# A change to a kernel

A Trainium2 kernel in raw Bass. Each change is traced through the code before it is run; then its result is given, and at the end why.

## The inputs

From the reference program:

~~~python
kernel_name = 'mk_gnn_ffn_d1_gnn_r32_56d0f5'
~~~

The reference program's inputs, by name, type and shape:

~~~text
x: float32 [3125, 256]
src: int32 [53125]
dst: int32 [53125]
L0_gnn_W1a: float32 [256, 512]
L0_gnn_b1a: float32 [512]
L0_gnn_W1b: float32 [512, 512]
L0_gnn_b1b: float32 [512]
L0_gnn_W2a: float32 [512, 512]
L0_gnn_b2a: float32 [512]
L0_gnn_W2b: float32 [512, 256]
L0_gnn_b2b: float32 [256]
L0_gnn_eps1: float32 []
L0_gnn_eps2: float32 []
L0_ffn_Wg: float32 [256, 8]
L0_ffn_bg: float32 [8]
L0_ffn_W1: float32 [8, 256, 512]
L0_ffn_b1: float32 [8, 512]
L0_ffn_W2: float32 [8, 512, 256]
L0_ffn_b2: float32 [8, 256]
~~~

## The kernel

This version passes the check below. Parts that the changes do not touch are left out, as marked.

~~~python
from contextlib import ExitStack
import concourse.bass as bass
from concourse import mybir
F32 = mybir.dt.float32
F32R = mybir.dt.float32r
F16 = mybir.dt.float16
I32 = mybir.dt.int32
U8 = mybir.dt.uint8
ALU = mybir.AluOpType
ACT = mybir.ActivationFunctionType
AX_X = mybir.AxisListType.X
ds = bass.ds
P = 128
LN_EPS = 1e-5
DT = 16
NB = 8
IG = 7
TB = 4
SG = 5
BW = 4
UB = 3
def gnn_moe_kernel(nc, x, src, dst, W1a, b1a, W1b, b1b, W2a, b2a, W2b, b2b, eps1, eps2,
                   Wg, bg, W1, b1, W2, b2, out):
    N, D = x.shape
    H = W1a.shape[1]
    E = Wg.shape[1]
    EDGES = src.shape[0]
    TILES = -(-N // P)
    FULL = N // P
    TAIL = N - FULL * P
    NP = TILES * P
    KD, KH = D // P, H // P
    CHUNKS = -(-EDGES // P)
    CFULL = EDGES // P
    CTAIL = EDGES - CFULL * P
    CB = -(-CHUNKS // P)
    CLAST = CHUNKS - (CB - 1) * P
    ATILES = NP // DT
    ITEMS = CHUNKS + ATILES - 1
    IGROUPS = -(-ITEMS // (TB * IG)) * TB
    IPAD = IGROUPS * IG
    MC = TILES * DT
    SW = 2 * P
    STRIPS = -(-NP // SW)
    SLAST = NP - (STRIPS - 1) * SW
    BLKS = -(-TILES // BW)
    QG = TILES // SG
    DIRECT = 13
    BLOCKS = -(-(2 * N + E * (P - 1)) // (P * UB)) * UB
    RB = TILES + 1
    BTURNS = BLOCKS // UB
    BTURNS_MIN = -(-2 * N // (P * UB))
    RW = D + 1
    assert H == 512 and D == 256 and E == 8 and TAIL > 0 and CTAIL > 0 and CFULL == CHUNKS - 1
    assert TILES == QG * SG and BLKS * BW - TILES == BW - 1 and SLAST == P and MC <= 512
    assert CB == 4 and CLAST == 32 and ITEMS < IPAD and IGROUPS % TB == 0 and IPAD <= 1024
    assert ATILES % 8 == 0 and NB * 512 == 4096 and IG + 1 == 8 and (SW // DT) % 2 == 0
    with ExitStack() as ctx:
        def sb(name, shape, dt=F32):
            return ctx.enter_context(nc.sbuf_tensor(name, shape, dt))
        def at(off, name, shape, dt=F32):
            off = -(-off // 32) * 32
            with ExitStack() as s_:
                if off:
                    s_.enter_context(nc.sbuf_tensor(f"{name}_below", [P, off], U8))
                return s_.enter_context(nc.sbuf_tensor(name, shape, dt))
        def S(name):
            return ctx.enter_context(nc.semaphore(name))
        a_d = nc.dram_tensor("a_d", [STRIPS, P, TILES, SW], F32).ap()
        g_d = nc.dram_tensor("g_d", [TILES, P, 2 * H], F32).ap()
        rows_d = nc.dram_tensor("rows_d", [(E * RB + 1) * P, RW], F32).ap()
        w2b = sb("w2b", [P, KH, D])
        b2b_all = sb("b2b_all", [P, D])
# ... lines 74 to 82 left out
        before = sb("before", [P, P])
# ... lines 84 to 98 left out
        block_pos = sb("block_pos", [P, 2, BLOCKS])
        block_pos_i = sb("block_pos_i", [P, BLOCKS], I32)
        block_expert_i = sb("block_expert_i", [P, BLOCKS], I32)
        dest = sb("dest", [P, BLOCKS])
        dest_i = sb("dest_i", [P, UB], I32)
        put_before = sb("put_before", [P, BTURNS, UB])
        put_upto = sb("put_upto", [P, BLOCKS], I32)
        XPO = DIRECT * 2 * H * 4
        RING = XPO + TILES * 2 * D * 4
        Z3 = RING + 3 * 2 * SG * SW * 4
        X2 = Z3 + 38912
        assert TILES * 2 * H * 4 <= RING
        o = 0
        pick_m = [at(o + h * IG * MC * 2, f"pick_m{h}", [P, IG, MC], F16) for h in range(TB)]
        pick_s = [at(o + h * IG * P * 2 + TB * IG * MC * 2, f"pick_s{h}", [P, IG, P], F16) for h in range(TB)]
        o += 2 * IG * MC * 2
        edge_k, edge_h, edge_l = (at(o + k * CB * P * 2, f"edge_{c}", [P, CB, P], F16) for k, c in enumerate("khl"))
        o += 3 * CB * P * 2
        from_c = at(o, "from_c", [P, CB, IPAD], F16)
        o += CB * IPAD * 2
        in_c = at(o, "in_c", [P, CB, IPAD], F16)
        o += CB * IPAD * 2
        begun = at(o, "begun", [P, CB, ATILES], F16)
        o += CB * ATILES * 2
        o = max(o, TB * IG * (MC + P) * 2)
        item_h = at(o, "item_h", [P, IPAD], F16)
        o += IPAD * 2 + 16
        col_h = at(o, "col_h", [P, MC], F16)
        o += MC * 2
        ones_h = at(o, "ones_h", [P, 2], F16)
        zero = at(o + 32, "zero", [P, 1])
        o += 64
        item_neg = at(o, "item_neg", [P, IPAD])
        o += IPAD * 4
        key_part = at(o, "key_part", [P, IPAD])
        o += IPAD * 4
        key, src_low = (at(o + k * IPAD * 4, n, [P, IPAD, 2], F16) for k, n in enumerate(("key", "src_low")))
        o += 2 * IPAD * 4
        assert IPAD * 4 % 32 == 0 and o <= XPO
        o = X2 - 18432
        edge_s, edge_d, e1, e2, e3 = (at(o + k * CB * P * 4, n, [P, CB, P], I32)
                                      for k, n in enumerate(("edge_s", "edge_d", "e1", "e2", "e3")))
        o += 5 * CB * P * 4
        next_d = at(o, "next_d", [P, CB], I32)
        chunk_id = at(o + 32, "chunk_id", [P, CB])
        span_c = at(o + 64, "span_c", [P, 3, CB])
        o += 128
        item_row = at(o, "item_row", [P, IPAD])
        o += IPAD * 4
        row_t = at(o, "row_t", [P, IPAD])
        o += IPAD * 4
        assert o <= X2
        o = X2 + 20480
        table = at(o, "table", [P, IGROUPS, IG + 1], I32)
        o += IPAD // IG * (IG + 1) * 4
        ends = at(o, "ends", [P, ATILES // 2], I32)
        o += ATILES * 2
        assert o <= X2 + TILES * D * 4
        strip = at(RING, "strip", [P, 2, TILES, SW], F32R)
        row_i = at(RING, "row_i", [P, IPAD], I32)
        row_ends = at(RING + IPAD * 4, "row_ends", [P, ATILES])
        assert RING + 2 * TILES * SW * 4 <= X2 - 18432
        xp_f = at(XPO, "xp_f", [P, TILES, 2, D])
        xp = at(XPO, "xp", [P, TILES, 2, D], F32R)
        w1a = at(X2, "w1a", [P, KD, H])
        w1b = at(X2 + KD * H * 4, "w1b", [P, KH, H])
        w2a = at(X2 + (KD + KH) * H * 4, "w2a", [P, KH, H])
        ring = at(RING, "ring", [P, 3, 2, SG, SW], F32R)
        aT = at(Z3, "aT", [P, KD, BW * P])
        hT = at(Z3 + 4096, "hT", [P, KH, BW * P])
# ... lines 169 to 205 left out
        psum = ctx.enter_context(nc.psum_tensor("psum", [P, 8 * 512], F32))
        bank = [psum[:, i * 512:(i + 1) * 512] for i in range(8)]
        NWEIGHTS = 13
        edges_in, pad_made, x_in, weights_in, consts = (
            S("edges_in"), S("pad_made"), S("x_in"), S("weights_in"), S("consts"))
        spans_made, cols_made, cols_read, counted, tables_made = (
            S("spans_made"), S("cols_made"), S("cols_read"), S("counted"), S("tables_made"))
        onehots, items_done, bank_free, evac = S("onehots"), S("items_done"), S("bank_free"), S("evac")
# ... lines 214 to 218 left out
        aT_out, up, up_out, mid, mid_out, down, g_hi, g_lo = (
            S("aT_out"), S("up"), S("up_out"), S("mid"), S("mid_out"), S("down"), S("g_hi"), S("g_lo"))
# ... lines 221 to 236 left out
        CP = [P] * (CB - 1) + [CLAST]
        def twice(row):
            return row.rearrange("p (i a) -> p i a", a=1).to_broadcast([P, IPAD, 2])
        def tiles_of(b):
            return range(b * BW, min(b * BW + BW, TILES))
        def width(b):
            return len(tiles_of(b)) * P
        def group_of(L, b, q):
            return (L * BLKS + b) * QG + q
        def after(L, b):
            return (L, b + 1) if b + 1 < BLKS else (L + 1, 0)
        def diag_of(b, q):
            return [t for t in tiles_of(b) if t // SG == q]
# ... lines 250 to 255 left out
        def strips_of(b):
            return range(2 * b, min(2 * b + 2, STRIPS))
        def staged_slot(t):
            return t - DIRECT if DIRECT <= t < FULL else None
        def middle_turns(engine):
            engine.wait_ge(blocks_made, 1)
            return engine.value_load(turns_i[0:1, 0:1], min_val=BTURNS_MIN - 2, max_val=BTURNS - 2)
        block = ctx.enter_context(nc.Block())
        @block.sync
        def _(sp):
            C3 = (CB - 1) * P
            sp.wait_ge(pad_made, 3)
            for to, of in ((edge_d, dst), (edge_s, src)):
                sp.dma_start(to[:, 0:CB - 1, :], of[0:C3 * P].rearrange("(b p e) -> p b e", p=P, e=P)).then_inc(edges_in, 16)
                sp.dma_start(to[0:CLAST - 1, CB - 1, :], of[C3 * P:CFULL * P].rearrange("(p e) -> p e", e=P)).then_inc(edges_in, 16)
                sp.dma_start(to[CLAST - 1:CLAST, CB - 1, 0:CTAIL],
                             of[CFULL * P:EDGES].rearrange("(p e) -> p e", p=1)).then_inc(edges_in, 16)
# ... lines 273 to 296 left out
            def load_group(L, b, q):
                g = group_of(L, b, q)
                if g >= 3:
                    sp.wait_ge(ring_used, g - 2)
                if q == 0:
                    for s in strips_of(b):
                        sp.wait_ge(strip_put[s], 16)
                if width(b) == BW * P:
                    sp.dma_start(ring[:, g % 3, :, :, :].bitcast(F32),
                                 a_d[2 * b:2 * b + 2, :, q * SG:q * SG + SG, :].rearrange("u p s d -> p u s d")).then_inc(ring_in[g % 3], 16)
                else:
                    sp.dma_start(ring[:, g % 3, 0, :, 0:P].bitcast(F32), a_d[2 * b, :, q * SG:q * SG + SG, 0:P]).then_inc(ring_in[g % 3], 16)
            for s in range(STRIPS):
                sp.wait_ge(evac, min((s + 1) * (SW // DT), ATILES) // 2)
                w = SW if s < STRIPS - 1 else SLAST
                sp.dma_start(a_d[s, :, :, 0:w], strip[:, s % 2, :, 0:w].bitcast(F32)).then_inc(strip_put[s], 16)
            for s in range(STRIPS - 2, STRIPS):
                sp.wait_ge(strip_put[s], 16)
            def put_residual(b):
                sp.wait_ge(x2_made, b + 1)
                t0, n = b * BW, len(tiles_of(b))
                if n == BW:
                    sp.dma_start(out[t0 * P:(t0 + n) * P, :].rearrange("(t p) d -> p t d", p=P), xs[:, t0:t0 + n, :]).then_inc(out_put, 16)
                else:
                    sp.dma_start(out[t0 * P:N, :], xs[0:TAIL, t0, :]).then_inc(out_put, 16)
            for L in range(2):
                for b in range(BLKS):
                    for q in range(QG):
                        load_group(L, b, q)
                        if L == 1 and 1 <= b < BLKS - 1 and q == QG - 1:
                            put_residual(b - 1)
                        if (L, b, q) == (1, 0, 2):
# ... lines 329 to 346 left out
            sp.dma_start(b2_all[:, :, :].rearrange("p e d -> p (e d)"),
                         b2.rearrange("e d -> (e d)").rearrange("(a n) -> a n", a=1).to_broadcast([P, E * D])).then_inc(bias2_in, 16)
            def load_block(m, c):
                u = c % UB
                pos = sp.value_load(block_pos_i[0:1, ds(m * UB + c, 1)], min_val=0, max_val=E * RB)
                if c >= UB:
                    sp.wait_ge(bx_turned, m * UB + (c + 1 - UB))
                    sp.wait_ge(dest_made, m * UB + (c + 1 - UB))
                sp.dma_start(xb[:, u, :], rows_d.rearrange("(b p) r -> b p r", p=P)[ds(pos, 1), :, :]
                             .rearrange("b p r -> (b p) r")).then_inc(block_in[u], 16)
            sp.wait_ge(ends_made, 1)
            for e in range(E):
                end = sp.value_load(ends_i[0:1, e:e + 1], min_val=e * RB * P, max_val=e * RB * P + N)
                sp.dma_start(rows_d[ds(end, P), :], fill[:, :]).then_inc(fill_put, 16)
            middle = middle_turns(sp)
            for k in range(2):
# ... lines 363 to 370 left out
        def _(pool):
            f32 = dict(allow_small_or_imprecise_dtypes=True)
            pool.memset(edge_s[0:CLAST, CB - 1, :], 0).then_inc(pad_made, 1)
            pool.memset(edge_d[0:CLAST, CB - 1, :], -1).then_inc(pad_made, 1)
            pool.memset(next_d[:, :], NP - 1).then_inc(pad_made, 1)
            pool.memset(xp_f[:, FULL, 1, :], 0.0).then_inc(pad_made, 1)
            pool.iota(chunk_id[:, :], [[P, CB]], base=0, channel_multiplier=1, **f32).then_inc(consts, 1)
            pool.iota(item_h[:, :], [[1, IPAD]], base=0, channel_multiplier=0, **f32).then_inc(consts, 1)
            pool.memset(ones_h[:, :], 1.0).then_inc(consts, 1)
            pool.memset(zero[:, :], 0.0).then_inc(consts, 1)
            pool.iota(item_neg[:, :], [[-512, IPAD]], base=0, channel_multiplier=0, **f32).then_inc(consts, 1)
            pool.iota(item_row[0:1, :], [[1, IPAD]], base=1, channel_multiplier=0, **f32).then_inc(consts, 1)
            pool.iota(col_h[:, :], [[1, MC]], base=0, channel_multiplier=0, **f32).then_inc(consts, 1)
            pool.memset(ones[:, :], 1.0).then_inc(consts, 1)
            pool.memset(ident[:, :], 0.0).then_inc(consts, 1)
# ... lines 386 to 398 left out
            def norm(t):
                pool.tensor_scalar(xp_f[:, t, 1, :], xp_f[:, t, 1, :], ln[:, 4, t:t + 1], ln[:, 5, t:t + 1],
                                   ALU.mult, ALU.add).then_inc(xn_made, 1)
            def round_x(t):
                pool.wait_ge(xn_made, t + 1)
                pool.tensor_copy(xp[:, t, 0, :], xp_f[:, t, 1, :]).then_inc(xn_hi, 1)
            def split_x(t):
                pool.wait_ge(xn_hi, t + 1)
                pool.tensor_tensor(xp[:, t, 1, :], xp_f[:, t, 1, :], xp[:, t, 0, :].bitcast(F32), ALU.subtract).then_inc(xp_made, 1)
# ... lines 408 to 425 left out
            for b in range(BLKS):
# ... lines 427 to 434 left out
                for j, t in enumerate(tiles_of(b)):
                    r = P if t < FULL else TAIL
                    for c in range(2):
                        pool.indirect_dma_start(rows_d[:, :], bass.IndirectOffsetOnAxis(slot_i[0:r, c, t:t + 1], 0),
                                                rows[0:r, k, j, :], None).then_inc(scattered[k], 16)
            middle = middle_turns(pool)
            pool.wait_ge(out_put, 16 * BLKS)
            def add_rows(u):
                pool.nop(nofuse=True)
                pool.indirect_dma_start(out[:, :], bass.IndirectOffsetOnAxis(dest_i[:, u:u + 1], 0), yb[:, u, :], None,
                                        bounds_check=N - 1, oob_is_err=False,
                                        compute_op=ALU.add).then_inc(block_put[u], 16)
            def other_expert(i, u):
                landed = pool.value_load(put_upto[0:1, ds(i, 1)], min_val=16, max_val=16 * BTURNS)
                pool.wait_ge(block_put[(u - 1) % UB], landed)
# ... lines 450 to 465 left out
        def _(act):
            C3 = (CB - 1) * P
            act.wait_ge(pad_made, 3)
            with nc.allow_non_contiguous_dma(reason="the first target of every chunk"):
                act.dma_start(next_d[:, 0:CB - 1], dst[P:P + C3 * P].rearrange("(b p e) -> p b e", p=P, e=P)[:, :, 0:1]
                              .rearrange("p b e -> p (b e)")).then_inc(edges_in, 16)
                act.dma_start(next_d[0:CLAST - 2, CB - 1:CB], dst[P + C3 * P:CFULL * P].rearrange("(p e) -> p e", e=P)[:, 0:1]).then_inc(edges_in, 16)
                act.dma_start(next_d[CLAST - 2:CLAST - 1, CB - 1:CB],
                              dst[CFULL * P:CFULL * P + 1].rearrange("(p e) -> p e", p=1)).then_inc(edges_in, 16)
            act.wait_ge(cols_made, 3)
            act.copy(src_low[:, :, :], twice(psum[:, 2048:2048 + IPAD])).then_inc(cols_read, 1)
            act.wait_ge(var_made, 1)
            act.activation(ln[:, 1, :], ln[:, 0, :], ACT.Sqrt).then_inc(root_made, 1)
            end_of = [act.alloc_register(f"end_of{k}") for k in range(4)]
            end = act.alloc_register("end")
            def pair(p):
                return psum[:, (p % 4) * 1024:(p % 4) * 1024 + 1024].rearrange("p (t c) -> p t c", t=2)[:, :, 0:MC]
            def clear(p):
                act.copy(pair(p), zero[:, :].rearrange("p (a b) -> p a b", a=1).to_broadcast([P, 2, MC])).then_inc(bank_free, 1)
            act.wait_ge(tables_made, 2)
            act.wait_ge(cols_read, 2)
            for p in range(NB // 2):
                clear(p)
            for p in range(ATILES // 2):
                if p % 4 == 0:
                    act.load(end_of, ends[0:1, p:p + 4])
                s, c = 2 * p // (SW // DT), 2 * p % (SW // DT)
                if c == 0 and s >= 2:
                    act.wait_ge(strip_put[s - 2], 16)
                act.reg_alu(end, end_of[p % 4], 1, ALU.max)
                act.wait_ge(items_done, act.snap(end, min_val=1, max_val=IPAD))
                act.copy(strip[:, s % 2, :, c * DT:(c + 2) * DT].rearrange("p s (t d) -> p t s d", t=2),
                         pair(p).rearrange("p t (s d) -> p t s d", d=DT)).then_inc(evac, 1)
                if p + NB // 2 < ATILES // 2:
                    act.wait_ge(evac, p + 1)
                    clear(p)
            def take_sums(b):
                act.wait_ge(ring_used, group_of(0, b, QG))
                for f in range(KD):
                    act.copy(aT[:, f, 0:width(b)], bank[(b % 2) * KD + f][:, 0:width(b)]).then_inc(aT_out, 1)
            def relus(b, sem, to, bias, done):
                for m in range(KH):
                    act.wait_ge(sem, b * KH + m + 1)
                    act.activation(to[:, m, 0:width(b)], bank[4 + m][:, 0:width(b)], ACT.Relu, bias=bias[:, m:m + 1]).then_inc(done, 1)
            def round_g(b):
                for j, t in enumerate(tiles_of(b)):
                    act.wait_ge(down, t + 1)
                    n = staged_slot(t)
                    if n is None:
                        act.copy(gp[:, t, 0, :], bank[4 + j]).then_inc(g_hi, 1)
                    else:
                        if n >= 2:
                            act.wait_ge(g_put[n % 2], 16 * (n // 2))
                        act.copy(g_st[:, n % 2, 0, :], bank[4 + j]).then_inc(g_hi, 1)
            act.wait_ge(weights_in, 16 * NWEIGHTS)
            for b in range(BLKS):
# ... lines 522 to 525 left out
            def residual(b):
                act.wait_ge(ring_used, group_of(1, b, QG))
                if b:
                    act.wait_ge(w2b_done, b * BW)
                for f in range(KH):
                    act.activation(a2T[:, f, 0:width(b)], bank[(b % 2) * 4 + f][:, 0:width(b)], ACT.Relu,
                                   bias=b2a_c[:, f:f + 1]).then_inc(a2T_out, 1)
            def root(b):
                act.wait_ge(x2_var, b + 1)
                act.activation(ln[:, 1, b * BW:b * BW + len(tiles_of(b))], ln[:, 0, b * BW:b * BW + len(tiles_of(b))],
                               ACT.Sqrt).then_inc(x2_root, 1)
            def take_turned(b):
                n = len(tiles_of(b))
                act.wait_ge(xn2_turned, b + 1)
                for h in range(0, n, 2):
                    k = min(2, n - h)
                    act.copy(gT[:, h:h + k, :, :].rearrange("p j k n -> p (j k n)"),
                             bank[(b % 2) * 4 + 2 + h // 2][:, 0:k * D]).then_inc(xn2_out, 1)
# ... lines 544 to 547 left out
            def take_x(m, c):
                act.wait_ge(bx_turned, m * UB + (c + 1))
                act.copy(xbT[:, :, :], bank[3][:, 0:KD * P].rearrange("p (k n) -> p k n", k=KD)).then_inc(bx_out, 1)
            def gelu(m, c):
                u = c % UB
                e = act.value_load(block_expert_i[0:1, ds(m * UB + c, 1)], min_val=0, max_val=E - 1)
                act.wait_ge(bh, m * UB + (c + 1))
                if c >= UB:
                    act.wait_ge(by, m * UB + (c + 1 - UB))
                act.nop(nofuse=True)
                for k in range(KH):
                    act.activation(hbT[u][:, k, :], bank[u][:, k * P:k * P + P], ACT.Gelu,
                                   bias=b1_c[:, ds(e, 1), k:k + 1].rearrange("p e k -> p (e k)")).then_inc(bg_out, 1)
            middle = middle_turns(act)
            take_x(0, 0)
# ... lines 563 to 575 left out
        def _(pe):
            HALVES = ((0, 512), (512, IPAD - 512))
            pe.wait_ge(consts, 19)
            pe.wait_ge(spans_made, 1)
            for o_, n in HALVES:
                for b in range(CB):
                    mm = pe.matmul(psum[0:1, 3072 + o_:3072 + o_ + n], ones_h[0:CP[b], 0:1], from_c[0:CP[b], b, o_:o_ + n],
                                   start=(b == 0), stop=(b == CB - 1))
            for b in range(CB):
                mm = pe.matmul(psum[0:1, 3072 + IPAD:3072 + IPAD + ATILES], ones_h[0:CP[b], 0:1], begun[0:CP[b], b, :],
                               start=(b == 0), stop=(b == CB - 1))
            mm.then_inc(counted, 1)
            pe.wait_ge(spans_made, 2)
            for k, of in enumerate((edge_h, edge_k, edge_l)):
                for o_, n in HALVES:
                    for b in range(CB):
                        mm = pe.matmul(psum[:, k * 1024 + o_:k * 1024 + o_ + n], of[0:CP[b], b, :], in_c[0:CP[b], b, o_:o_ + n],
                                       start=(b == 0), stop=(b == CB - 1))
                mm.then_inc(cols_made, 1)
            reg = [pe.alloc_register(f"item{k}") for k in range(IG + 1)]
            turn = pe.alloc_register("turn")
            pe.wait_ge(tables_made, 2)
            with pe.Fori(0, IGROUPS // TB) as n:
                for h in range(TB):
                    for k in range(0, IG + 1, 4):
                        pe.load(reg[k:k + 4], table[0:1, ds(n * TB + h, 1), k:k + 4].rearrange("p g k -> p (g k)"))
                    pe.reg_alu(turn, reg[IG], 1, ALU.max)
                    pe.wait_ge(bank_free, pe.snap(turn, min_val=1, max_val=ATILES // 2))
                    pe.wait_ge(onehots, n * TB + (h + 1))
                    for k in range(IG):
                        off = pe.snap(reg[k], min_val=0, max_val=(NB - 1) * 512)
                        pe.matmul(psum[:, ds(off, MC)], pick_s[h][:, k, :], pick_m[h][:, k, :], start=False, stop=False,
                                  skip_group_check=True).then_inc(items_done, 1)
            def sums(L, b, q):
                g, w, pieces = group_of(L, b, q), width(b), (xp, gp)[L]
                F = (KD, KH)[L]
                base = ((b % 2) * KD, (b % 2) * 4)[L]
                pe.wait_ge(ring_in[g % 3], 16 * (g // 3 + 1))
                if diag_of(b, q):
                    pe.wait_ge(diag_made, diag_upto[L, b, q])
                for s in range(q * SG, q * SG + SG):
                    mine = s in tiles_of(b)
                    for k in range(2):
                        for f in range(F):
                            last = s == TILES - 1 and k == 1
                            to, of = bank[base + f], pieces[:, s, k, f * P:f * P + P]
                            moving = (ring[:, g % 3, :, s % SG, :] if w == BW * P else ring[:, g % 3, 0, s % SG, 0:P])
                            mm = pe.matmul(to[:, 0:w], of, moving, start=(s == 0 and k == 0), stop=last and not mine)
                            if mine:
                                j = s - b * BW
                                mm = pe.matmul(to[:, j * P:j * P + P], of, diag_lo[:, (L * BLKS + b) % 2, j, :], start=False, stop=last)
                mm.then_inc(ring_used, 1)
            def up_product(b):
                pe.wait_ge(aT_out, (b + 1) * KD)
                pe.wait_ge(g_lo, b * BW)
                for m in range(KH):
                    for k in range(KD):
                        mm = pe.matmul(bank[4 + m][:, 0:width(b)], w1a[:, k, m * P:m * P + P], aT[:, k, 0:width(b)],
                                       start=(k == 0), stop=(k == KD - 1))
                    mm.then_inc(up, 1)
            def mid_product(b):
                pe.wait_ge(up_out, (b + 1) * KH)
                for m in range(KH):
                    for k in range(KH):
                        mm = pe.matmul(bank[4 + m][:, 0:width(b)], w1b[:, k, m * P:m * P + P], hT[:, k, 0:width(b)],
                                       start=(k == 0), stop=(k == KH - 1))
                    mm.then_inc(mid, 1)
            def down_product(b, js):
                pe.wait_ge(mid_out, (b + 1) * KH)
                for j in js:
                    if b * BW + j >= TILES:
                        continue
                    for k in range(KH):
                        mm = pe.matmul(bank[4 + j], h2T[:, k, j * P:j * P + P], w2a[:, k, :], start=(k == 0), stop=(k == KH - 1))
                    mm.then_inc(down, 1)
            pe.wait_ge(evac, ATILES // 2)
            pe.wait_ge(xp_made, TILES)
            pe.wait_ge(weights_in, 16 * NWEIGHTS)
            for q in range(QG):
                sums(0, 0, q)
            for b in range(BLKS):
                L, nb = after(0, b)
# ... lines 658 to 678 left out
            def out_product(b):
                pe.wait_ge(a2T_out, (b + 1) * KH)
                for j, t in enumerate(tiles_of(b)):
                    for k in range(KH):
                        mm = pe.matmul(bank[(b % 2) * 4 + j // 2][:, (j % 2) * D:(j % 2) * D + D], a2T[:, k, j * P:j * P + P],
                                       w2b[:, k, :], start=(k == 0), stop=(k == KH - 1))
                    mm.then_inc(w2b_done, 1)
            def turn_rows(b):
                pe.wait_ge(xn2_made, b + 1)
                for j, t in enumerate(tiles_of(b)):
                    for k in range(KD):
                        mm = pe.transpose(bank[(b % 2) * 4 + 2 + j // 2][:, (j % 2) * D + k * P:(j % 2) * D + k * P + P],
                                          rows[:, b % 2, j, k * P:k * P + P], ident[:, :])
                mm.then_inc(xn2_turned, 1)
            def gate(b):
                n = len(tiles_of(b))
                pe.wait_ge(xn2_out, min((b + 1) * 2, 2 * BLKS - 1))
                for j in range(n):
                    for k in range(KD):
                        mm = pe.matmul(bank[(b % 2) * 4][:, j * E:j * E + E], gT[:, j, k, :], wg[:, k, :],
                                       start=(k == 0), stop=(k == KD - 1))
                mm.then_inc(gate_sum, 1)
            def place(b):
                pe.wait_ge(picked, b + 1)
                n = len(tiles_of(b))
                chosen = either[:, b * BW:b * BW + n, :].rearrange("p t e -> p (t e)")
                to = bank[(b % 2) * 4 + 1]
                pe.matmul(to[:, 0:n * E], before[:, :], chosen, start=True, stop=True)
                pe.matmul(to[:, BW * E:BW * E + n * E], ones[:, :], chosen, start=True, stop=True).then_inc(placed, 1)
# ... lines 708 to 732 left out
            def turn_x(m, c):
                u = c % UB
                pe.wait_ge(block_in[u], m * 16 + (c // UB + 1) * 16)
                for k in range(KD):
                    mm = pe.transpose(bank[3][:, k * P:k * P + P], xb[:, u, k * P:k * P + P], ident[:, :])
                mm.then_inc(bx_turned, 1)
            def first_product(m, c):
                u = c % UB
                pe.wait_ge(bx_out, m * UB + (c + 1))
                pe.wait_ge(w_copied, m * UB + (c + 1))
                if c >= UB:
                    pe.wait_ge(bg_out, m * (UB * KH) + (c + 1 - UB) * KH)
                for q in range(KH):
                    for k in range(KD):
                        mm = pe.matmul(bank[u][:, q * P:q * P + P], w_now[u][:, k, q * P:q * P + P], xbT[:, k, :],
                                       start=(k == 0), stop=(k == KD - 1))
                mm.then_inc(bh, 1)
            def second_product(m, c):
                u = c % UB
                e = pe.value_load(block_expert_i[0:1, ds(m * UB + c, 1)], min_val=0, max_val=E - 1)
                if c >= UB:
                    pe.wait_ge(by_out, m * UB + (c + 1 - UB))
                for k in range(KH):
                    pe.wait_ge(bg_out, m * (UB * KH) + (c * KH + k + 1))
                    mm = pe.matmul(bank[5 + u][:, 0:D], hbT[u][:, k, :], we2[:, ds(e, 1), k, :].rearrange("p e n -> p (e n)"),
                                   start=(k == 0), stop=(k == KH - 1))
                mm.then_inc(by, 1)
            def step(m, c):
                first_product(m, c + 1)
                turn_x(m, c + 2)
                second_product(m, c)
# ... lines 764 to 778 left out
        def _(v):
            made = [0]
            def then(ins):
                made[0] += 1
                ins.then_inc(dve, 1)
                v.wait_ge(dve, made[0])
            v.wait_ge(edges_in, 16 * 9)
            v.wait_ge(consts, 7)
            v.tensor_scalar(e1[:, 0:CB - 1, :], edge_d[:, 0:CB - 1, :], 4, None, ALU.arith_shift_right)
            v.tensor_scalar(e1[0:CLAST, CB - 1, :], edge_d[0:CLAST, CB - 1, :], 4, None, ALU.arith_shift_right)
            then(v.tensor_scalar(next_d[:, :], next_d[:, :], 4, None, ALU.arith_shift_right))
            first_, start_, end_ = (span_c[:, k, :] for k in range(3))
            for b in range(CB):
                r = slice(0, CP[b])
                v.tensor_copy(first_[r, b:b + 1], e1[r, b, 0:1])
                v.tensor_tensor(start_[r, b:b + 1], e1[r, b, 0:1], chunk_id[r, b:b + 1], ALU.add)
            then(v.tensor_tensor(end_, next_d[:, :], chunk_id[:, :], ALU.add))
            v.memset(first_[0:1, 0:1], 0.0)
            then(v.memset(start_[0:1, 0:1], 0.0))
            for b in range(CB):
                r = slice(0, CP[b])
                v.tensor_scalar(from_c[r, b, :], item_h[r, :], start_[r, b:b + 1], None, ALU.is_ge)
                ins = v.tensor_scalar(begun[r, b, :], item_h[r, 0:ATILES], first_[r, b:b + 1], None, ALU.is_ge)
            then(ins)
            v.tensor_copy(key_part[0:1, 0:1], item_neg[0:1, 0:1]).then_inc(spans_made, 1)
            for b in range(CB):
                r = slice(0, CP[b])
                v.scalar_tensor_tensor(out=in_c[r, b, :], in0=item_h[r, :], scalar=end_[r, b:b + 1], in1=from_c[r, b, :],
                                       op0=ALU.is_le, op1=ALU.mult)
            for b0, b1, n in ((0, CB - 1, P), (CB - 1, CB, CLAST)):
                bs, r = slice(b0, b1), slice(0, n)
                v.tensor_tensor(edge_h[r, bs, :], e1[r, bs, :],
                                chunk_id[r, bs].rearrange("p (b e) -> p b e", e=1).to_broadcast([n, b1 - b0, P]), ALU.add)
                v.tensor_scalar(e2[r, bs, :], edge_s[r, bs, :], 127, None, ALU.bitwise_and)
                v.tensor_scalar(e3[r, bs, :], edge_s[r, bs, :], 7, 4, ALU.arith_shift_right, ALU.logical_shift_left)
                then(v.tensor_scalar(edge_d[r, bs, :], edge_d[r, bs, :], DT - 1, None, ALU.bitwise_and))
                v.tensor_copy(edge_l[r, bs, :], e2[r, bs, :])
                ins = v.tensor_tensor(edge_k[r, bs, :], e3[r, bs, :], edge_d[r, bs, :], ALU.add)
            ins.then_inc(spans_made, 1)
            v.wait_ge(counted, 1)
            one = slice(0, 1)
            then(v.tensor_tensor(row_t[one, :], item_row[one, :], psum[one, 3072:3072 + IPAD], ALU.subtract))
            then(v.tensor_scalar(row_t[one, :], row_t[one, :], float(ATILES - 1), None, ALU.min))
            then(v.tensor_copy(row_i[one, :], row_t[one, :]))
            v.tensor_scalar(table[one, :, 0:IG], row_i[one, :].rearrange("p (g k) -> p g k", k=IG), NB - 1, 9,
                            ALU.bitwise_and, ALU.logical_shift_left)
            last_t = row_i[one, :].rearrange("p (g k) -> p g k", k=IG)[:, :, IG - 1:IG]
            then(v.tensor_scalar(table[one, :, IG:IG + 1], last_t, 1, None, ALU.arith_shift_right))
            v.tensor_scalar(table[one, :, IG:IG + 1], table[one, :, IG:IG + 1], 1, None, ALU.add).then_inc(tables_made, 1)
            then(v.tensor_tensor(row_ends[one, :], psum[one, 3072 + IPAD:3072 + IPAD + ATILES], item_row[one, 0:ATILES], ALU.add))
            odd = row_ends[one, :].rearrange("p (k t) -> p k t", t=2)[:, :, 1]
            then(v.tensor_scalar(ends[one, :], odd, -1.0, None, ALU.add))
            v.memset(ends[one, ATILES // 2 - 1:ATILES // 2], IPAD).then_inc(tables_made, 1)
            v.wait_ge(cols_made, 2)
            then(v.scalar_tensor_tensor(out=key_part[:, :], in0=psum[:, 0:IPAD], scalar=512.0, in1=item_neg[:, :],
                                        op0=ALU.mult, op1=ALU.add))
            then(v.tensor_tensor(key_part[:, :], key_part[:, :], psum[:, 1024:1024 + IPAD], ALU.add))
            v.tensor_scalar(key[:, :, :], twice(key_part[:, :]), -512.0, 512.0, ALU.max, ALU.min).then_inc(cols_read, 1)
            def rstd_of(lo, hi, roots, n_roots, made_sem):
                veps, root, rec, quo, rstd = (ln[:, k, lo:hi] for k in range(5))
# ... lines 839 to 842 left out
                then(v.tensor_tensor(veps, st[2], st[5], ALU.add))
                v.tensor_scalar(mean, mean, 0.5, None, ALU.mult)
                then(v.tensor_scalar(half_gap, half_gap, 0.5, None, ALU.mult))
                v.tensor_scalar(veps, veps, 1.0 / D, LN_EPS, ALU.mult, ALU.add)
                then(v.tensor_tensor(half_gap, half_gap, half_gap, ALU.mult))
# ... lines 848 to 861 left out
            def onehot_group(i, h):
                def tables(to, of, n):
                    return v.tensor_tensor(to[h][:, :, :].rearrange("p k (c a) -> p k c a", a=2),
                                           of[:, ds(i, IG), :].rearrange("p k (c a) -> p k c a", c=1).to_broadcast([P, IG, n // 2, 2]),
                                           col_h[:, 0:n].rearrange("p (k c a) -> p k c a", k=1, a=2).to_broadcast([P, IG, n // 2, 2]),
                                           ALU.is_equal)
                tables(pick_s, src_low, P)
                tables(pick_m, key, MC).then_inc(onehots, 1)
            v.wait_ge(consts, 19)
            v.wait_ge(cols_read, 2)
            for h in range(TB):
                onehot_group(h * IG, h)
            with v.Fori(1, IGROUPS // TB) as n:
                for h in range(TB):
                    v.wait_ge(items_done, n * (TB * IG) + (h - TB + 1) * IG)
                    onehot_group(n * (TB * IG) + h * IG, h)
            v.wait_ge(weights_in, 16 * NWEIGHTS)
# ... lines 879 to 892 left out
            def rest_of_g(b):
                for j, t in enumerate(tiles_of(b)):
                    n = staged_slot(t)
                    v.wait_ge(g_hi, t + 1)
                    hi, lo = ((gp[:, t, k, :] for k in range(2)) if n is None else (g_st[:, n % 2, k, :] for k in range(2)))
                    v.tensor_tensor(lo, bank[4 + j], hi.bitcast(F32), ALU.subtract).then_inc(g_lo, 1)
# ... lines 899 to 914 left out
            def add_residual(b):
                if b == 0:
                    v.wait_ge(xs_biased, 1)
                for j, t in enumerate(tiles_of(b)):
                    if j % 2 == 0:
                        v.wait_ge(w2b_done, min(t + 2, TILES))
                    ins = v.tensor_tensor(xs[:, t, :], xs[:, t, :], bank[(b % 2) * 4 + j // 2][:, (j % 2) * D:(j % 2) * D + D], ALU.add)
                ins.then_inc(x2_made, 1)
                v.wait_ge(x2_made, b + 1)
# ... lines 924 to 936 left out
            def pick_block(b):
# ... lines 938 to 956 left out
                if b == BLKS - 1:
                    then(v.tensor_tensor(either[:, ts, :], first[:, ts, :], second[:, ts, :], ALU.add))
                    v.tensor_scalar(either[:, FULL, :], either[:, FULL, :], real[:, :], None, ALU.mult).then_inc(picked, 1)
                else:
                    v.tensor_tensor(either[:, ts, :], first[:, ts, :], second[:, ts, :], ALU.add).then_inc(picked, 1)
# ... lines 962 to 1030 left out
            then(v.scalar_tensor_tensor(out=block_pos[:, 1, :], in0=block_row[:, :], scalar=1.0 / P, in1=block_pos[:, 0, :],
                                        op0=ALU.mult, op1=ALU.add))
            v.tensor_scalar(block_pos_i[:, :], block_pos[:, 1, :], float(E * RB), None, ALU.min).then_inc(blocks_made, 1)
            v.wait_ge(blocks_made, 1)
            def prepare(m, c):
                i, u = m * UB + c, c % UB
                v.wait_ge(block_in[u], m * 16 + (c // UB + 1) * 16)
                v.tensor_copy(dest[:, ds(i, 1)], xb[:, u, D:D + 1]).then_inc(dest_made, 1)
                e = v.value_load(block_expert_i[0:1, ds(i, 1)], min_val=0, max_val=E - 1)
                if c >= UB:
                    v.wait_ge(bh, m * UB + (c + 1 - UB))
                v.tensor_copy(w_now[u][:, :, :], we1[:, ds(e, 1), :, :].rearrange("p e k n -> p (e k) n")).then_inc(w_copied, 1)
            def take_y(m, c):
                i, u = m * UB + c, c % UB
                e = v.value_load(block_expert_i[0:1, ds(i, 1)], min_val=0, max_val=E - 1)
                v.wait_ge(dest_made, m * UB + (c + 1))
                if c >= UB:
                    v.wait_ge(block_put[u], m * 16 + (c // UB) * 16)
                v.tensor_copy(dest_i[:, u:u + 1], dest[:, ds(i, 1)])
                v.wait_ge(by, m * UB + (c + 1))
                v.tensor_tensor(yb[:, u, :], bank[5 + u][:, 0:D], b2_all[:, ds(e, 1), :].rearrange("p e d -> p (e d)"),
                                ALU.add).then_inc(by_out, 1)
# ... lines 1053 to 1066 left out
_INS = ['x', 'src', 'dst', 'L0_gnn_W1a', 'L0_gnn_b1a', 'L0_gnn_W1b', 'L0_gnn_b1b', 'L0_gnn_W2a', 'L0_gnn_b2a',
        'L0_gnn_W2b', 'L0_gnn_b2b', 'L0_gnn_eps1', 'L0_gnn_eps2', 'L0_ffn_Wg', 'L0_ffn_bg', 'L0_ffn_W1', 'L0_ffn_b1',
        'L0_ffn_W2', 'L0_ffn_b2']
def kernel(**inputs):
# ... lines 1071 to 1076 left out
    for name in _INS:
        a = _np.ascontiguousarray(inputs[name]).reshape(_np.shape(inputs[name]) or (1,))
        arrays[f"in_{name}_dram"] = a
        args.append(nc.dram_tensor(f"in_{name}_dram", a.shape, _mybir.dt.from_np(a.dtype), kind="ExternalInput").ap())
    shape = tuple(inputs["x"].shape)
    args.append(nc.dram_tensor("out_0_dram", shape, _mybir.dt.float32, kind="ExternalOutput").ap())
# ... lines 1083 to 1086 left out
~~~

## The check

Each version is built for the chip and then run in the instruction-level simulator with its race detector on. The run must end, and the outputs must be finite and agree with the reference within bounds. A version can fail by a data race, a semaphore race, a deadlock, NaN or inf, wrong values, a read of memory that it has not written, or a refusal by the build. The simulator fills memory that was never written with NaN and refuses most reads of bytes that still belong to an earlier tile. The race detector takes semaphore waits and drains, with what follows from them, as order. Queue order serves between TensorE's matmuls and transposes, except in the row-tile case below; on another engine it does not order a compute instruction's write after an earlier compute instruction's read, whatever the distance. It also counts as data races, when nothing orders them, two engines on one PSUM bank and 32-partition quadrant, reads included; two matmuls from different row tiles of one tiling mode into one bank and quadrant; and two Pool instructions in which different Q7 cores both read or both write the same 16 partitions, the cores being counted from each operand's start partition. A wait on an engine's compute instruction covers its earlier compute instructions. Most reads of SBUF or PSUM bytes last written under another tensor's name are refused, padding included.

## Change 1, to the kernel above

~~~diff
--- before.py
+++ after.py
@@ -12,10 +12,11 @@
 ds = bass.ds
 P = 128
 LN_EPS = 1e-5
-DT = 16
-NB = 8
-IG = 7
-TB = 4
+DT = 8
+SLOT = 256
+QT = 4
+IG = 8
+TB = 3
 SG = 5
 BW = 4
 UB = 3
@@ -40,6 +41,7 @@
     IGROUPS = -(-ITEMS // (TB * IG)) * TB
     IPAD = IGROUPS * IG
     MC = TILES * DT
+    QUADS = ATILES // QT
     SW = 2 * P
     STRIPS = -(-NP // SW)
     SLAST = NP - (STRIPS - 1) * SW
@@ -53,8 +55,8 @@
     RW = D + 1
     assert H == 512 and D == 256 and E == 8 and TAIL > 0 and CTAIL > 0 and CFULL == CHUNKS - 1
     assert TILES == QG * SG and BLKS * BW - TILES == BW - 1 and SLAST == P and MC <= 512
-    assert CB == 4 and CLAST == 32 and ITEMS < IPAD and IGROUPS % TB == 0 and IPAD <= 1024
-    assert ATILES % 8 == 0 and NB * 512 == 4096 and IG + 1 == 8 and (SW // DT) % 2 == 0
+    assert CB == 4 and CLAST == 32 and ITEMS < IPAD and IGROUPS % TB == 0 and IPAD <= 1024 - QUADS
+    assert ATILES % (4 * QT) == 0 and SLOT * 16 == 4096 and MC <= SLOT and (SW // DT) % QT == 0 and DT * QT == 32
     with ExitStack() as ctx:
         def sb(name, shape, dt=F32):
             return ctx.enter_context(nc.sbuf_tensor(name, shape, dt))
@@ -118,8 +120,8 @@
         o += CB * IPAD * 2
         in_c = at(o, "in_c", [P, CB, IPAD], F16)
         o += CB * IPAD * 2
-        begun = at(o, "begun", [P, CB, ATILES], F16)
-        o += CB * ATILES * 2
+        begun = at(o, "begun", [P, CB, QUADS], F16)
+        o += CB * QUADS * 2
         o = max(o, TB * IG * (MC + P) * 2)
         item_h = at(o, "item_h", [P, IPAD], F16)
         o += IPAD * 2 + 16
@@ -150,13 +152,13 @@
         assert o <= X2
         o = X2 + 20480
         table = at(o, "table", [P, IGROUPS, IG + 1], I32)
-        o += IPAD // IG * (IG + 1) * 4
-        ends = at(o, "ends", [P, ATILES // 2], I32)
-        o += ATILES * 2
+        o += -(-IPAD // IG * (IG + 1) * 4 // 32) * 32
+        ends = at(o, "ends", [P, QUADS], I32)
+        o += QUADS * 4
         assert o <= X2 + TILES * D * 4
         strip = at(RING, "strip", [P, 2, TILES, SW], F32R)
         row_i = at(RING, "row_i", [P, IPAD], I32)
-        row_ends = at(RING + IPAD * 4, "row_ends", [P, ATILES])
+        row_ends = at(RING + IPAD * 4, "row_ends", [P, QUADS])
         assert RING + 2 * TILES * SW * 4 <= X2 - 18432
         xp_f = at(XPO, "xp_f", [P, TILES, 2, D])
         xp = at(XPO, "xp", [P, TILES, 2, D], F32R)
@@ -307,7 +309,7 @@
                 else:
                     sp.dma_start(ring[:, g % 3, 0, :, 0:P].bitcast(F32), a_d[2 * b, :, q * SG:q * SG + SG, 0:P]).then_inc(ring_in[g % 3], 16)
             for s in range(STRIPS):
-                sp.wait_ge(evac, min((s + 1) * (SW // DT), ATILES) // 2)
+                sp.wait_ge(evac, min((s + 1) * (SW // DT), ATILES) // QT)
                 w = SW if s < STRIPS - 1 else SLAST
                 sp.dma_start(a_d[s, :, :, 0:w], strip[:, s % 2, :, 0:w].bitcast(F32)).then_inc(strip_put[s], 16)
             for s in range(STRIPS - 2, STRIPS):
@@ -478,27 +480,27 @@
             act.activation(ln[:, 1, :], ln[:, 0, :], ACT.Sqrt).then_inc(root_made, 1)
             end_of = [act.alloc_register(f"end_of{k}") for k in range(4)]
             end = act.alloc_register("end")
-            def pair(p):
-                return psum[:, (p % 4) * 1024:(p % 4) * 1024 + 1024].rearrange("p (t c) -> p t c", t=2)[:, :, 0:MC]
+            def quad(p):
+                return psum[:, (p % 4) * 1024:(p % 4) * 1024 + 1024].rearrange("p (t c) -> p t c", t=QT)[:, :, 0:MC]
             def clear(p):
-                act.copy(pair(p), zero[:, :].rearrange("p (a b) -> p a b", a=1).to_broadcast([P, 2, MC])).then_inc(bank_free, 1)
+                act.copy(quad(p), zero[:, :].rearrange("p (a b) -> p a b", a=1).to_broadcast([P, QT, MC])).then_inc(bank_free, 1)
             act.wait_ge(tables_made, 2)
             act.wait_ge(cols_read, 2)
-            for p in range(NB // 2):
+            for p in range(4):
                 clear(p)
-            for p in range(ATILES // 2):
+            for p in range(QUADS):
                 if p % 4 == 0:
                     act.load(end_of, ends[0:1, p:p + 4])
-                s, c = 2 * p // (SW // DT), 2 * p % (SW // DT)
+                s, c = p // (SW // (DT * QT)), p % (SW // (DT * QT))
                 if c == 0 and s >= 2:
                     act.wait_ge(strip_put[s - 2], 16)
                 act.reg_alu(end, end_of[p % 4], 1, ALU.max)
                 act.wait_ge(items_done, act.snap(end, min_val=1, max_val=IPAD))
-                act.copy(strip[:, s % 2, :, c * DT:(c + 2) * DT].rearrange("p s (t d) -> p t s d", t=2),
-                         pair(p).rearrange("p t (s d) -> p t s d", d=DT)).then_inc(evac, 1)
-                if p + NB // 2 < ATILES // 2:
+                act.copy(strip[:, s % 2, :, c * DT * QT:(c + 1) * DT * QT].rearrange("p s (t d) -> p t s d", t=QT),
+                         quad(p).rearrange("p t (s d) -> p t s d", d=DT)).then_inc(evac, 1)
+                if p + 4 < QUADS:
                     act.wait_ge(evac, p + 1)
-                    clear(p)
+                    clear(p + 4)
             def take_sums(b):
                 act.wait_ge(ring_used, group_of(0, b, QG))
                 for f in range(KD):
@@ -582,7 +584,7 @@
                     mm = pe.matmul(psum[0:1, 3072 + o_:3072 + o_ + n], ones_h[0:CP[b], 0:1], from_c[0:CP[b], b, o_:o_ + n],
                                    start=(b == 0), stop=(b == CB - 1))
             for b in range(CB):
-                mm = pe.matmul(psum[0:1, 3072 + IPAD:3072 + IPAD + ATILES], ones_h[0:CP[b], 0:1], begun[0:CP[b], b, :],
+                mm = pe.matmul(psum[0:1, 3072 + IPAD:3072 + IPAD + QUADS], ones_h[0:CP[b], 0:1], begun[0:CP[b], b, :],
                                start=(b == 0), stop=(b == CB - 1))
             mm.then_inc(counted, 1)
             pe.wait_ge(spans_made, 2)
@@ -598,12 +600,13 @@
             with pe.Fori(0, IGROUPS // TB) as n:
                 for h in range(TB):
                     for k in range(0, IG + 1, 4):
-                        pe.load(reg[k:k + 4], table[0:1, ds(n * TB + h, 1), k:k + 4].rearrange("p g k -> p (g k)"))
+                        m = min(k + 4, IG + 1)
+                        pe.load(reg[k:m], table[0:1, ds(n * TB + h, 1), k:m].rearrange("p g k -> p (g k)"))
                     pe.reg_alu(turn, reg[IG], 1, ALU.max)
-                    pe.wait_ge(bank_free, pe.snap(turn, min_val=1, max_val=ATILES // 2))
+                    pe.wait_ge(bank_free, pe.snap(turn, min_val=1, max_val=QUADS))
                     pe.wait_ge(onehots, n * TB + (h + 1))
                     for k in range(IG):
-                        off = pe.snap(reg[k], min_val=0, max_val=(NB - 1) * 512)
+                        off = pe.snap(reg[k], min_val=0, max_val=4096 - SLOT)
                         pe.matmul(psum[:, ds(off, MC)], pick_s[h][:, k, :], pick_m[h][:, k, :], start=False, stop=False,
                                   skip_group_check=True).then_inc(items_done, 1)
             def sums(L, b, q):
@@ -648,7 +651,7 @@
                     for k in range(KH):
                         mm = pe.matmul(bank[4 + j], h2T[:, k, j * P:j * P + P], w2a[:, k, :], start=(k == 0), stop=(k == KH - 1))
                     mm.then_inc(down, 1)
-            pe.wait_ge(evac, ATILES // 2)
+            pe.wait_ge(evac, QUADS)
             pe.wait_ge(xp_made, TILES)
             pe.wait_ge(weights_in, 16 * NWEIGHTS)
             for q in range(QG):
@@ -784,9 +787,9 @@
                 v.wait_ge(dve, made[0])
             v.wait_ge(edges_in, 16 * 9)
             v.wait_ge(consts, 7)
-            v.tensor_scalar(e1[:, 0:CB - 1, :], edge_d[:, 0:CB - 1, :], 4, None, ALU.arith_shift_right)
-            v.tensor_scalar(e1[0:CLAST, CB - 1, :], edge_d[0:CLAST, CB - 1, :], 4, None, ALU.arith_shift_right)
-            then(v.tensor_scalar(next_d[:, :], next_d[:, :], 4, None, ALU.arith_shift_right))
+            v.tensor_scalar(e1[:, 0:CB - 1, :], edge_d[:, 0:CB - 1, :], 3, None, ALU.arith_shift_right)
+            v.tensor_scalar(e1[0:CLAST, CB - 1, :], edge_d[0:CLAST, CB - 1, :], 3, None, ALU.arith_shift_right)
+            then(v.tensor_scalar(next_d[:, :], next_d[:, :], 3, None, ALU.arith_shift_right))
             first_, start_, end_ = (span_c[:, k, :] for k in range(3))
             for b in range(CB):
                 r = slice(0, CP[b])
@@ -798,7 +801,7 @@
             for b in range(CB):
                 r = slice(0, CP[b])
                 v.tensor_scalar(from_c[r, b, :], item_h[r, :], start_[r, b:b + 1], None, ALU.is_ge)
-                ins = v.tensor_scalar(begun[r, b, :], item_h[r, 0:ATILES], first_[r, b:b + 1], None, ALU.is_ge)
+                ins = v.tensor_scalar(begun[r, b, :], item_h[r, QT - 1:ATILES:QT], first_[r, b:b + 1], None, ALU.is_ge)
             then(ins)
             v.tensor_copy(key_part[0:1, 0:1], item_neg[0:1, 0:1]).then_inc(spans_made, 1)
             for b in range(CB):
@@ -810,7 +813,7 @@
                 v.tensor_tensor(edge_h[r, bs, :], e1[r, bs, :],
                                 chunk_id[r, bs].rearrange("p (b e) -> p b e", e=1).to_broadcast([n, b1 - b0, P]), ALU.add)
                 v.tensor_scalar(e2[r, bs, :], edge_s[r, bs, :], 127, None, ALU.bitwise_and)
-                v.tensor_scalar(e3[r, bs, :], edge_s[r, bs, :], 7, 4, ALU.arith_shift_right, ALU.logical_shift_left)
+                v.tensor_scalar(e3[r, bs, :], edge_s[r, bs, :], 7, 3, ALU.arith_shift_right, ALU.logical_shift_left)
                 then(v.tensor_scalar(edge_d[r, bs, :], edge_d[r, bs, :], DT - 1, None, ALU.bitwise_and))
                 v.tensor_copy(edge_l[r, bs, :], e2[r, bs, :])
                 ins = v.tensor_tensor(edge_k[r, bs, :], e3[r, bs, :], edge_d[r, bs, :], ALU.add)
@@ -820,15 +823,14 @@
             then(v.tensor_tensor(row_t[one, :], item_row[one, :], psum[one, 3072:3072 + IPAD], ALU.subtract))
             then(v.tensor_scalar(row_t[one, :], row_t[one, :], float(ATILES - 1), None, ALU.min))
             then(v.tensor_copy(row_i[one, :], row_t[one, :]))
-            v.tensor_scalar(table[one, :, 0:IG], row_i[one, :].rearrange("p (g k) -> p g k", k=IG), NB - 1, 9,
+            v.tensor_scalar(table[one, :, 0:IG], row_i[one, :].rearrange("p (g k) -> p g k", k=IG), 4096 // SLOT - 1, 8,
                             ALU.bitwise_and, ALU.logical_shift_left)
             last_t = row_i[one, :].rearrange("p (g k) -> p g k", k=IG)[:, :, IG - 1:IG]
-            then(v.tensor_scalar(table[one, :, IG:IG + 1], last_t, 1, None, ALU.arith_shift_right))
+            then(v.tensor_scalar(table[one, :, IG:IG + 1], last_t, 2, None, ALU.arith_shift_right))
             v.tensor_scalar(table[one, :, IG:IG + 1], table[one, :, IG:IG + 1], 1, None, ALU.add).then_inc(tables_made, 1)
-            then(v.tensor_tensor(row_ends[one, :], psum[one, 3072 + IPAD:3072 + IPAD + ATILES], item_row[one, 0:ATILES], ALU.add))
-            odd = row_ends[one, :].rearrange("p (k t) -> p k t", t=2)[:, :, 1]
-            then(v.tensor_scalar(ends[one, :], odd, -1.0, None, ALU.add))
-            v.memset(ends[one, ATILES // 2 - 1:ATILES // 2], IPAD).then_inc(tables_made, 1)
+            then(v.tensor_tensor(row_ends[one, :], psum[one, 3072 + IPAD:3072 + IPAD + QUADS], item_row[one, QT - 1:ATILES:QT], ALU.add))
+            then(v.tensor_scalar(ends[one, :], row_ends[one, :], -1.0, None, ALU.add))
+            v.memset(ends[one, QUADS - 1:QUADS], IPAD).then_inc(tables_made, 1)
             v.wait_ge(cols_made, 2)
             then(v.scalar_tensor_tensor(out=key_part[:, :], in0=psum[:, 0:IPAD], scalar=512.0, in1=item_neg[:, :],
                                         op0=ALU.mult, op1=ALU.add))
~~~

### Trace

**Step 1. Hunks in order.**
- Constants: DT 16→8, IG 7→8, TB 4→3; NB is replaced by SLOT 256 and QT 4.
- QUADS is new; the asserts are rewritten.
- `begun`, `table` and `row_ends` change shape. `o` after `table` is rounded to 32.
- SP: the `evac` wait divides by QT.
- ACT: `pair` becomes `quad`, four 256-column slots over two banks; `bank_free` and `evac` now count quads.
- PE: the `begun` matmul is QUADS wide, 9 registers are loaded per group, offsets reach 3840, and the final `evac` wait is QUADS.
- DVE: shifts by 3, strided `begun`, a new table mask and shift, and `ends` taken directly from `row_ends`.

**Step 2. Sizes.** TILES is a multiple of 5, is 1 mod 4, satisfies the old TILES*16 <= 512, and QG must exceed 2 because of `(L, b, q) == (1, 0, 2)`. So TILES = 25 and NP = 3200. CHUNKS = 3*128+32 = 416. New values: ATILES 400, ITEMS 815, IGROUPS = ceil(815/24)*3 = 102, IPAD 816, MC 200, QUADS 100. The asserts hold: 815 < 816, 816 <= 924, 400 % 16 = 0, 200 <= 256, 32 % 4 = 0.

**Step 3. Is the item to slot mapping right?** `table` holds `(row & 15) << 8`. Row r lands at (r%16)*256, and `quad(r//4)` starts at (r//4 % 4)*1024 with slots of 256, so they agree. Row 399 gives slot 15, offset 3840, and 3840+200 stays in bank 7. No slot crosses a bank. Turn is (row>>2)+1, and clear of quad q makes `bank_free` q+1.

**Step 4. Can PE and ACT meet in one bank, or deadlock?** A quad owns two banks exclusively. ACT reads quad p after `items_done` reaches `ends[p]`. For t = 4p+3 that is chunks begun by t, plus t+1, minus 1, the exact count of items with tile <= t. The strided `item_h[r, 3:400:4]` and `item_row[one, 3:400:4]` each give 100 elements, matching QUADS. PE enters quad p+4 only at `bank_free` p+5, after `clear(p + 4)`, which follows the wait on `evac` p+1. Eight items advance at most seven tiles, hence at most two quads. The group holding the last item of quad p needs at most `bank_free` p+3, while p+4 clears are already done. Middle trip p=50: 54 clears stand, and at most 53 are needed. Last: `ends[99]` = 816 = 102*8 matmuls. No deadlock.

**Step 5. Accumulation bits.** Every matmul in the loop has `start=False`. The earlier counting matmuls leave bits set in some columns and clear in others, for example bank 1 beyond column 304. The Trainium skill's PSUM page says a zero seed is safe either way, and ACT seeds 0. Two slots in one bank do not disturb each other, since nothing in the loop issues `start`. The counting outputs, 3072..3888 then 3888..3988, keep to banks 6 and 7.

**Step 6. One-hot buffers.** DVE writes group g = 3n+h after `items_done` >= (g-2)*8, which is the end of group g-3, the last reader of buffer h. At n=1, h=0 this is 8. Correct.

**Step 7. Edge arithmetic.** Shift 3 and mask 7 match DT 8. `edge_k` = (src>>7)<<3 plus dst&7, below 200. `edge_h` reaches 805, exact in fp16. Pad item 815 has no chunk, so its key clamps to -512 and matches no column.

**Step 8. Upper layouts.** `table` takes 102*9*4 = 3672, rounded to 3680 by the expression; `ends` takes 400. The sum 20480+4080 = 24560 <= 25600. The area from X2-18432 uses 10240+128+6528 = 16896. Both fit. `pe.load` with m = 4, 8, 9 stays inside the nine registers and the nine columns. Its rows are 36 bytes apart; the Trainium skill does not say that register loads want more than element alignment.

**Step 9. Low layout, in bytes.** Do the tensors still sit apart after `at` rounds an offset that `o` itself does not carry?
- Pick area: o = 2*8*200*2 = 6400.
- `edge_*`: 3*1024, o = 9472.
- `from_c`: 6528, o = 16000. `in_c`: o = 22528.
- `begun`: 800, o = 23328. The maximum with 24*328*2 = 15744 leaves 23328, which is 729*32.
- `item_h` at 23328, 1632 bytes. `o += IPAD * 2 + 16` gives 24976, which is 780.5*32.
- `col_h = at(o, ...)`: rounded to 24992. It takes 400 bytes, up to 25392.
- `o += MC * 2` gives 25376, exactly 793*32, so `ones_h` starts at 25376.

Thus `ones_h`, 4 bytes at 25376..25380, lies inside `col_h`, on its elements 192 and 193. The former sizes gave 29568 + 1232 + 16 = 30816 = 963*32, so the 16 was then a rounding pad. Now 1632 is already 51*32, and the 16 breaks the alignment. `zero` at 25408 is clear of `col_h`.

**Step 10. Who writes these bytes last before the read?** Pool issues `pool.memset(ones_h[:, :], 1.0)` first and four instructions later `pool.iota(col_h[:, :], [[1, MC]], ...)`, covering all 200 columns. Both start at partition 0, so each Q7 core overwrites its own 16 partitions in its own order. PE starts with `pe.wait_ge(consts, 19)`, which covers both, then runs `pe.matmul(psum[0:1, 3072 + o_:...], ones_h[0:CP[b], 0:1], from_c[...])`. The stationary bytes were last written under the name `col_h` and hold 192, not 1. The check refuses such a read. Were it allowed, the chunk counts would be 192 times too large and the item rows wrong.

**Step 11. Could another failure come earlier?** The overlapping Pool writes are a write after a write on the same cores of one engine; the stated detector rules name the write after a read and different cores, so a race report is possible but less likely. The remaining low tensors are separate: `item_neg` at 25440 = 795*32, and `IPAD * 4` = 3264 = 102*32; the end 38496 is below XPO 53248. DVE reads of `item_h` before the first PE matmul touch no overlap.

**Step 12. Forecast.** The quad scheme, counts and waits hold. The certain fault is the placement: `ones_h` falls inside `col_h`, and the first counting matmul would read bytes belonging to another tensor. A refusal of that read should come first, ahead of a possible race between the two Pool writes and of the wrong counts behind it. Partly left-out functions do not bear on this.

Verdict before the run: it reads memory that it has not written, or goes out of bounds (chance of passing: 4 in 100).

### Result

The version failed with a data race.

~~~text
RaceCondition: Single-core race (core 0)
WRITE(col_h) without proper synchronization with prior op WRITE(ones_h) which is Pool instruction #12, but this WRITE is only synchronized with Pool instructions through #4.
Prior Instruction I-552 :  PL Memset out=[dt.float16@ones_h_set:[[2, 128], [1, 2]]] mode=Const constant=15360  update:S[consts]++1
Current Instruction I-556 :  PL Iota out=[dt.float16@col_h_set:[[200, 128], [1, 200]]] pattern=[[1, 200]] base=0 channel_multiplier=0  update:S[consts]++1
~~~

## Trying a fix

Step 9 found this overlap, and step 11 allowed for the reported race: Pool's `WRITE(col_h)`, I-556, crosses its `WRITE(ones_h)`, I-552 (Pool instruction #12), while synchronized only through #4. Both `item_h` and `col_h` need sizes rounded to 32 bytes, which separates the tensors without an extra wait.

~~~diff
--- before.py
+++ after.py
@@ -125,7 +125,7 @@
         o = max(o, TB * IG * (MC + P) * 2)
         item_h = at(o, "item_h", [P, IPAD], F16)
-        o += IPAD * 2 + 16
+        o += -(-IPAD * 2 // 32) * 32
         col_h = at(o, "col_h", [P, MC], F16)
-        o += MC * 2
+        o += -(-MC * 2 // 32) * 32
         ones_h = at(o, "ones_h", [P, 2], F16)
         zero = at(o + 32, "zero", [P, 1])
~~~

`col_h` now occupies 24960 to 25360, `ones_h` starts at 25376, `zero` at 25408 and `item_neg` at 25440. The later tensors keep their addresses and end at 38496, below `XPO`. No count changes. The race stopped the run early, so a later fault may still be hidden: the nine-register load with 36-byte rows, or a left-out line. The printed quad counts and waits agree, so a pass is likely. Chance of passing: 84 in 100.

The patched version passed the check.

The run confirms that the Pool race is gone and no other fault shows; the patched version was not run on a chip. The patch cures the overlap, adding no wait and giving up nothing of the change. "Both `item_h` and `col_h` need sizes rounded" is false: with `item_h` rounded, an unrounded `col_h` ends at 25360 and `at` still puts `ones_h` at 25376. Neither rounding was run alone.

## Why change 1 failed

The check takes waits and drains as order and lets queue order serve between TensorE's matmuls and transposes, except in the row-tile case, so Pool's queue order did not order these two writes to the same bytes; the message shows that. Before the change, disjoint addresses protected these lines, not a wait.

A chip would be harmed too (not run). Whichever write lands last, either `ones_h` holds 192 or two column numbers in `col_h` hold 1.

The trace in hindsight. Steps 9 and 10 found the overlap with correct addresses. Step 11 went wrong in calling a race report "less likely" because "the stated detector rules name the write after a read and different cores". The check's clause about a write after an earlier read exempts no pair of writes. Step 12 and the verdict carried the error on: they put the refusal of the read first and named a read of unwritten memory, where the run reports the race between the two writes. Step 5 also names the wrong matmuls in its example: bank 1 was written by the `edge_h` column sums, not by the counting matmuls, which keep to banks 6 and 7. Its conclusion about the zero seed does not depend on that.

The printed Pool code shows only `.then_inc(consts, 1)` on both instructions and no wait between them, so the race could be foreseen. It also comes first in order: PE cannot start its counting matmul before `pe.wait_ge(consts, 19)`, after both writes. The refused read in step 10 and the wrong counts would follow from the same overlap, and no run shows them. The pass of the patched version also bears out the quad counts and waits of steps 3 and 4.

To carry over. When shapes change under hand-placed tensors, recompute each start and end in bytes, especially where the allocator rounds an offset that the running total does not. If two tensors that share bytes are both written on Pool, and no wait or drain, nor what follows from one, orders the second write after the first, this check can report the pair as a race. Here it did so before any later read.
